# A change to a kernel

A Trainium2 kernel in raw Bass. Each change is traced through the code before it is run; then its result is given, and at the end why.

## The inputs

From the reference program:

~~~python
kernel_name = 'mk_xattn_seq_d4_seqx_r8_913f70'
~~~

The reference program's inputs, by name, type and shape:

~~~text
x: float32 [4, 512, 128]
ctx_2048: float32 [4, 77, 256]
mask_S_fk1: float32 [512]
mask_S_fk0: float32 [512]
L0_xattn_Wq: float32 [128, 1024]
L0_xattn_Wk: float32 [256, 1024]
L0_xattn_Wv: float32 [256, 1024]
L0_xattn_Wo: float32 [1024, 128]
L0_xattn_bo: float32 [128]
L0_xattn_token_indices_A: int32 [2]
L0_xattn_token_indices_B: int32 [2]
L1_xattn_wq: float32 [128, 128]
L1_xattn_wk: float32 [256, 32]
L1_xattn_wv: float32 [256, 32]
L1_xattn_wo: float32 [128, 128]
L1_xattn_norm_w: float32 [128]
L2_xattn_Wq: float32 [128, 1024]
L2_xattn_Wk: float32 [256, 1024]
L2_xattn_Wv: float32 [256, 1024]
L2_xattn_Wo: float32 [1024, 128]
L2_xattn_bo: float32 [128]
L2_xattn_token_indices_A: int32 [2]
L2_xattn_token_indices_B: int32 [2]
L3_xattn_Wq: float32 [128, 1024]
L3_xattn_Wk: float32 [256, 1024]
L3_xattn_Wv: float32 [256, 1024]
L3_xattn_Wo: float32 [1024, 128]
L3_xattn_bo: float32 [128]
L3_xattn_token_indices_A: int32 [2]
L3_xattn_token_indices_B: int32 [2]
~~~

## The kernel

This version passes the check below. Parts that the changes do not touch are left out, as marked.

~~~python
from contextlib import ExitStack
import concourse.bass as bass
from concourse import mybir
F32 = mybir.dt.float32
F32R = mybir.dt.float32r
I32 = mybir.dt.int32
ALU = mybir.AluOpType
ACT = mybir.ActivationFunctionType
AX = mybir.AxisListType
LAYERS = 4
BATCH, SEQ, C = 4, 512, 128
KEYS, CTX = 77, 256
HEADS, HDIM = 16, 64
INNER = HEADS * HDIM
P = 128
TILES = BATCH * SEQ // P
TPB = SEQ // P
HK = HEADS * KEYS
BK = BATCH * KEYS
CHUNKS = [(c * P, min(P, HK - c * P)) for c in range((HK + P - 1) // P)]
QUADS = [CHUNKS[0:4], CHUNKS[4:8], CHUNKS[8:10]]
NQ = len(QUADS)
HPB = 4
HALF = 2 * HPB
OUT_PARTS = [(0, 3), (3, 6), (6, 8), (8, 10)]
KC = CTX // P
PAIRS = INNER // P
SUPPRESS = 20.0
RING = 4
MARKED = 4
NORM_W, SCALE, MEAN, EPS, BO = range(5)
TURN_BANK, OUT_BANK = 4, 7
def now(*steps):
    return [(step, n, 0) for step, n in steps]
def ahead(*steps):
    return [(step, n, 1) for step, n in steps]
def tile_step(s, *beside):
    steps = [("scores", s + 3)] if s + 3 < TILES else []
    steps += [("normalise", s + 1)] if 0 <= s + 1 < TILES else []
    steps += [("shift", s + 3)] if s + 3 < TILES else []
    steps += [("exp", s + 2)] if 0 <= s + 2 < TILES else []
    steps += [("residual", s // TPB - 2)] if s >= 8 and s % TPB == 0 else []
    steps += list(beside)
    steps += [("turn", s)] if s >= 0 else []
    steps += [("output", s - TPB)] if s >= TPB else []
    steps += [("split", s // TPB - 2)] if s >= 8 and s % TPB == 1 else []
    return steps
REST = ahead(*tile_step(-3, ("norm", 0), ("w", 0), ("w", 1)), *tile_step(-2, ("w", 2), ("w", 3), ("w", 4)),
             *tile_step(-1, ("w", 5), ("w", 6), ("w", 7)))
FIRST = (ahead(("scale", 0), ("turn_w", 0), ("kv", 0), ("kv", 1), ("m", 0))
         + [x for c in range(1, PAIRS)
            for x in (ahead(("kv", c + 1)) if c < PAIRS - 1 else []) + ahead(("m", c))
            + (ahead(("turn_x", c - 3)) if 3 <= c < 3 + BATCH else [])]
         + REST)
TILE_STEPS = [x for s in range(13) for x in tile_step(s, *([("vw", s)] if s < BATCH else []))]
LAYER = (
    now(*TILE_STEPS) + ahead(("scale", 0)) + now(*tile_step(13)) + ahead(("turn_w", 0))
    + now(*tile_step(14)) + ahead(("kv", 0)) + now(*tile_step(15)) + ahead(("kv", 1))
    + now(("residual", 2)) + ahead(("m", 0), ("kv", 2)) + now(("output", 12)) + ahead(("m", 1), ("kv", 3))
    + now(("split", 2), ("output", 13)) + ahead(("m", 2), ("kv", 4)) + now(("output", 14))
    + ahead(("m", 3), ("kv", 5)) + now(("output", 15)) + ahead(("m", 4), ("kv", 6))
    + now(("residual", 3)) + ahead(("m", 5), ("kv", 7)) + now(("split", 3)) + ahead(("m", 6), ("m", 7)) + REST)
LAST = now(*[x for x in TILE_STEPS if x[0] != "split"]) + now(
    *[x for s in (13, 14, 15) for x in tile_step(s) if x[0] != "split"],
    ("residual", 2), ("final", 0), ("output", 12), ("output", 13), ("final", 1), ("output", 14), ("final", 2),
    ("output", 15), ("residual", 3), ("final", 3))
def build(nc, x, ctx, wq, wk, wv, wo, vectors, idx, ranks, out):
    with ExitStack() as stack:
        def sb(name, shape, dt=F32):
            return stack.enter_context(nc.sbuf_tensor(name, shape, dt))
        def sem(name):
            return stack.enter_context(nc.semaphore(name))
        ps = stack.enter_context(nc.psum_tensor("ps", [P, 8, 512], F32))
        vectors_sb = sb("vectors_sb", [P, P + 5 * LAYERS + 2 * TPB])
        ident_sb = vectors_sb[:, 0:P]
        small_sb = vectors_sb[:, P:P + 5 * LAYERS].rearrange("p (l n) -> p l n", n=5)
        mask_sb = vectors_sb[:, P + 5 * LAYERS:].rearrange("p (s j) -> p s j", j=TPB)
        x_sb = sb("x_sb", [P, TILES, C])
        xsq = x_sb[:].rearrange("p (b j) c -> p b (j c)", b=BATCH)
        xT = sb("xT", [P, BATCH, SEQ])
        xT_hi = sb("xT_hi", [P, BATCH, SEQ], F32R)
        xT_lo = sb("xT_lo", [P, BATCH, SEQ], F32R)
        ones = sb("ones", [P, 1])
        halfs = sb("halfs", [P, TILES])
        msum = sb("msum", [P, TILES])
        inv = sb("inv", [P, TILES])
        bo_now = sb("bo_now", [P, 1])
        rowscale = sb("rowscale", [P, LAYERS])
        ctx_sb = sb("ctx_sb", [KEYS, BATCH, CTX])
        ctxT = sb("ctxT", [P, KC, BK])
        wq_sb = sb("wq_sb", [P, INNER])
        wk_sb = sb("wk_sb", [P, KC, INNER])
        wv_sb = sb("wv_sb", [P, KC, INNER])
        wo_sb = sb("wo_sb", [P, PAIRS, C])
        wqT = sb("wqT", [P, PAIRS, C])
        m_hi = sb("m_hi", [P, BATCH, HEADS, KEYS], F32R)
        m_lo = sb("m_lo", [P, BATCH, HEADS, KEYS], F32R)
        vwT = sb("vwT", [P, BATCH, HEADS, KEYS])
        kT = vwT[:, 0:2].rearrange("p b h k -> p (b h k)").rearrange("p (c n) -> p c n", n=BK)
        vw = sb("vw", [P, BATCH, len(CHUNKS), C])
        vT = vw[:, 0:2].rearrange("p b c n -> p (b c n)")[:, 0:PAIRS * BK].rearrange("p (c n) -> p c n", n=BK)
        prob = sb("prob", [P, RING, HK])
        mx = sb("mx", [P, RING, HEADS])
        tot = sb("tot", [P, RING, HEADS])
        rec = sb("rec", [P, RING, HEADS])
        pT = sb("pT", [P, 2, len(CHUNKS), SEQ])
# ... lines 107 to 119 left out
        in_place = sb("in_place", [P, LAYERS, 2, MARKED])
        bias_a = sb("bias_a", [P, TPB, MARKED])
        bias = sb("bias", [P, TPB, MARKED])
# ... lines 123 to 127 left out
        idx_sb = sb("idx_sb", [KEYS, LAYERS, 4], I32)
# ... lines 129 to 136 left out
        sides = scratch(LAYERS, 2, P)
        order = sb("order", [KEYS, LAYERS, KEYS])
        s_idx = sem("s_idx")
        s_const = sem("s_const")
        s_ctx = sem("s_ctx")
        s_x = sem("s_x")
        s_wq, s_wk, s_wv, s_wo = sem("s_wq"), sem("s_wk"), sem("s_wv"), sem("s_wo")
# ... lines 144 to 149 left out
        s_order = sem("s_order")
        s_ind_mm = sem("s_ind_mm")
        s_ind = sem("s_ind")
        s_bias = sem("s_bias")
        s_biased = sem("s_biased")
        s_xT_mm, s_xT_act = sem("s_xT_mm"), sem("s_xT_act")
        s_xhi, s_xlo = sem("s_xhi"), sem("s_xlo")
        s_xsq = sem("s_xsq")
        s_norm_mm, s_msum, s_inv = sem("s_norm_mm"), sem("s_msum"), sem("s_inv")
        s_wqs = sem("s_wqs")
        s_wqT_mm, s_wqT_act, s_wqT_dve = sem("s_wqT_mm"), sem("s_wqT_act"), sem("s_wqT_dve")
        s_ctx_mm, s_ctx_act, s_ctx_dve = sem("s_ctx_mm"), sem("s_ctx_act"), sem("s_ctx_dve")
        s_k_mm, s_k = sem("s_k_mm"), sem("s_k")
        s_v_mm, s_v = sem("s_v_mm"), sem("s_v")
        s_m_mm, s_mhi, s_mlo = sem("s_m_mm"), sem("s_mhi"), sem("s_mlo")
# ... lines 165 to 170 left out
        s_pT_mm, s_pT = sem("s_pT_mm"), sem("s_pT")
        s_out = sem("s_out")
        s_bo = sem("s_bo")
        s_biased_out = sem("s_biased_out")
        s_resid = sem("s_resid")
        s_fin_mm, s_fin = sem("s_fin_mm"), sem("s_fin")
        x_dram = x.rearrange("b (t p) c -> p (b t) c", p=P)
        out_dram = out.rearrange("b (t p) c -> p (b t) c", p=P)
        block = stack.enter_context(nc.Block())
        def by_head(ap):
            return ap.rearrange("p (h k) -> p h k", k=KEYS)
        def by_batch(bank):
            return bank[:, 0:BK].rearrange("p (b k) -> p b k", k=KEYS)
        def half_banks(h):
            return ps[:, 2 * h:2 * h + 2, 0:HPB * KEYS].rearrange("p a (h k) -> p a h k", k=KEYS)
        def walk(schedule, l, does):
            for step, n, later in schedule:
                if step in does:
                    does[step](l + later, n)
        def run(engine, does):
            walk(FIRST, -1, does)
            with engine.Fori(0, LAYERS - 1) as l:
                walk(LAYER, l, does)
            walk(LAST, LAYERS - 1, does)
        def first(l):
            return isinstance(l, int) and l == 0
        @block.sync
        def _(sp):
            for l in range(LAYERS):
                if l >= 1:
                    sp.wait_ge(s_wqT_mm, 2 * l)
                    sp.wait_ge(s_w_mm, l * HEADS)
                sp.dma_start(wq_sb[:], wq[l]).then_inc(s_wq, 16)
                sp.dma_start(wk_sb[:], wk[l].rearrange("(k p) n -> p k n", p=P)).then_inc(s_wk, 16)
                sp.dma_start(wv_sb[:], wv[l].rearrange("(k p) n -> p k n", p=P)).then_inc(s_wv, 16)
                if l == 0:
                    sp.dma_start(x_sb[:], x_dram).then_inc(s_x, 16)
                sp.dma_start(wo_sb[:], wo[l].rearrange("(c p) n -> p c n", p=P)).then_inc(s_wo, 16)
            for b in range(BATCH):
                sp.wait_ge(s_fin, b + 1)
                sp.dma_start(out_dram[:, TPB * b:TPB * (b + 1)], x_sb[:, TPB * b:TPB * (b + 1)]).then_inc(s_stored, 16)
            sp.wait_ge(s_stored, 16 * BATCH)
        @block.tensor
        def _(pe):
            pe.wait_ge(s_idx, 32)
            pe.wait_ge(s_marked, 1)
            nc.tensor.matmul(ps[0:KEYS, 4, 0:LAYERS], before_sb, marked, start=True, stop=True)
            nc.tensor.matmul(ps[0:KEYS, 4, LAYERS:2 * LAYERS], upto_sb, marked,
                             start=True, stop=True).then_inc(s_cum_mm, 1)
            pe.wait_ge(s_order, 1)
            for l in range(LAYERS):
                for side in range(2):
                    at = (2 * l + side) * MARKED
                    mm = nc.tensor.matmul(ps[:, 5, at:at + MARKED], sides[:, l, side], order[:, l, 0:MARKED],
                                          start=True, stop=True)
            mm.then_inc(s_ind_mm, 1)
            def turn_w(l, _):
                pe.wait_ge(s_wqs, l + 1)
                if first(l):
                    pe.wait_ge(s_const, 16)
                else:
                    pe.wait_ge(s_shift, l * (2 * TILES) - 1)
                for half in range(2):
                    for i in range(4):
                        c = 4 * half + i
                        mm = nc.tensor.transpose(ps[:, half, i * P:(i + 1) * P], wq_sb[:, c * P:(c + 1) * P], ident_sb)
                    mm.then_inc(s_wqT_mm, 1)
                if first(l):
                    pe.wait_ge(s_ctx, 16)
                else:
                    pe.wait_ge(s_shift, l * (2 * TILES))
                for kc in range(KC):
                    for b in range(BATCH):
                        mm = nc.tensor.matmul(ps[:, 2 + kc, b * KEYS:(b + 1) * KEYS], ctx_sb[:, b, kc * P:(kc + 1) * P],
                                              order[:, l], start=True, stop=True)
                    mm.then_inc(s_ctx_mm, 1)
            def turn_x(_, b):
                if b == 0:
                    pe.wait_ge(s_x, 16)
                    pe.wait_ge(s_ind, 1)
                for j in range(TPB):
                    mm = nc.tensor.transpose(ps[:, 4 + b, j * P:(j + 1) * P], x_sb[:, TPB * b + j], ident_sb)
                mm.then_inc(s_xT_mm, 1)
            def kv(l, c):
                if c == 0:
                    pe.wait_ge(s_wk, (l + 1) * 16)
                    pe.wait_ge(s_ctx_act, l + 1)
                    pe.wait_ge(s_ctx_dve, l + 1)
                    pe.wait_ge(s_wqT_act, l + 1)
                    pe.wait_ge(s_wqT_dve, l + 1)
                else:
                    pe.wait_ge(s_k, l * PAIRS + c)
                for kc in range(KC):
                    mm = nc.tensor.matmul(ps[:, 0, 0:BK], wk_sb[:, kc, c * P:(c + 1) * P], ctxT[:, kc],
                                          start=(kc == 0), stop=(kc == KC - 1))
                mm.then_inc(s_k_mm, 1)
                if c == 0:
                    pe.wait_ge(s_wv, (l + 1) * 16)
                else:
                    pe.wait_ge(s_v, l * PAIRS + c)
                for kc in range(KC):
                    mm = nc.tensor.matmul(ps[:, 1, 0:BK], wv_sb[:, kc, c * P:(c + 1) * P], ctxT[:, kc],
                                          start=(kc == 0), stop=(kc == KC - 1))
                mm.then_inc(s_v_mm, 1)
            def m(l, c):
                pe.wait_ge(s_k, l * PAIRS + (c + 1))
                for h in (2 * c, 2 * c + 1):
                    r = HDIM * (h % 2)
                    if h >= 2:
                        pe.wait_ge(s_mlo, l * HEADS + (h - 1))
                    nc.tensor.matmul(ps[:, 2 + h % 2, 0:BK], wqT[r:r + HDIM, c], kT[r:r + HDIM, c],
                                     start=True, stop=True).then_inc(s_m_mm, 1)
            def w(l, c):
                if c == 0:
                    pe.wait_ge(s_wo, (l + 1) * 16)
                    pe.wait_ge(s_v, l * PAIRS + PAIRS)
                    if first(l):
                        pe.wait_ge(s_xT_act, 4)
                for h in (2 * c, 2 * c + 1):
                    r = HDIM * (h % 2)
                    if h >= 3:
                        pe.wait_ge(s_w, l * HEADS + (h - 2))
                    nc.tensor.matmul(ps[:, TURN_BANK + h % 3, 0:BK], wo_sb[r:r + HDIM, c], vT[r:r + HDIM, c],
                                     start=True, stop=True).then_inc(s_w_mm, 1)
            def norm(l, _):
                pe.wait_ge(s_xsq, (l + 1) * BATCH)
                for t in range(TILES):
                    mm = nc.tensor.matmul(ps[:, OUT_BANK, t:t + 1], xsq[:, t // TPB, (t % TPB) * P:(t % TPB + 1) * P],
                                          ones[:], start=True, stop=True)
                mm.then_inc(s_norm_mm, 1)
            def vw_turn(l, b):
                if b == 0:
                    pe.wait_ge(s_w, l * HEADS + HEADS)
                flat = vwT[:, b].rearrange("p h k -> p (h k)")
                for q, quad in enumerate(QUADS):
                    if b >= 1:
                        pe.wait_ge(s_pT, l * (NQ * TILES) + (NQ * (b - 1) + q + 1))
                    for i, (at, n) in enumerate(quad):
                        mm = nc.tensor.transpose(ps[0:n, TURN_BANK + q, i * P:(i + 1) * P], flat[:, at:at + n],
                                                 ident_sb)
                    mm.then_inc(s_vw_mm, 1)
# ... lines 312 to 331 left out
            def turn(l, t):
                pe.wait_ge(s_prob, l * TILES + (t + 1))
                for q, quad in enumerate(QUADS):
                    n = NQ * t + q
                    if t < BATCH:
                        pe.wait_ge(s_vw, l * (NQ * BATCH) + (n + 1))
                    else:
                        pe.wait_ge(s_pT, l * (NQ * TILES) + (n - 2))
                    for i, (at, rows) in enumerate(quad):
                        mm = nc.tensor.transpose(ps[0:rows, TURN_BANK + q, i * P:(i + 1) * P],
                                                 prob[:, t % RING, at:at + rows], ident_sb)
                    mm.then_inc(s_pT_mm, 1)
            def output(l, part):
                b = part // TPB
                if part % TPB == 0:
                    pe.wait_ge(s_pT, l * (NQ * TILES) + NQ * TPB * (b + 1))
                    if b == 0:
                        pe.wait_ge(s_msum, l + 1)
                    else:
                        pe.wait_ge(s_biased_out, l * BATCH + b)
                for c in range(*OUT_PARTS[part % TPB]):
                    rows = CHUNKS[c][1]
# ... lines 354 to 357 left out
            def final(l, b):
                pe.wait_ge(s_resid, LAYERS * BATCH - BATCH + b + 1)
                pe.wait_ge(s_shift, LAYERS * 2 * TILES)
                for j in range(TPB):
                    mm = nc.tensor.transpose(ps[:, b, j * P:(j + 1) * P], xT[:, b, j * P:(j + 1) * P], ident_sb)
                mm.then_inc(s_fin_mm, 1)
            run(pe, {"turn_x": turn_x, "turn_w": turn_w, "kv": kv, "m": m, "w": w, "norm": norm, "vw": vw_turn,
                     "scores": scores, "turn": turn, "output": output, "final": final})
        @block.scalar
        def _(act):
            act.dma_start(idx_sb[:], idx).then_inc(s_idx, 16)
            act.dma_start(ranks_sb, ranks).then_inc(s_idx, 16)
            act.dma_start(ctx_sb[:], ctx.rearrange("b k d -> k b d")).then_inc(s_ctx, 16)
            act.dma_start(vectors_sb[:], vectors).then_inc(s_const, 16)
            def turn_x(_, b):
                act.wait_ge(s_xT_mm, b + 1)
                nc.scalar.copy(xT[:, b], ps[:, 4 + b]).then_inc(s_xT_act, 1)
                act.wait_ge(s_xT_act, b + 1)
                nc.scalar.copy(xT_hi[:, b], xT[:, b]).then_inc(s_xhi, 1)
            def biased_output(l, b):
                act.wait_ge(s_bo, l + 1)
                act.wait_ge(s_out, l * BATCH + (b + 1))
                nc.scalar.activation(xsq[:, b], ps[:, OUT_BANK], ACT.Identity, bias=bo_now[:]).then_inc(s_biased_out, 1)
            def split(l, b):
                act.wait_ge(s_resid, l * BATCH + (b + 1))
                nc.scalar.copy(xT_hi[:, b], xT[:, b]).then_inc(s_xhi, 1)
            def turn_w(l, _):
                act.wait_ge(s_wqT_mm, l * 2 + 1)
                nc.scalar.copy(wqT[:, 0:4].rearrange("p c n -> p (c n)"), ps[:, 0]).then_inc(s_wqT_act, 1)
                act.wait_ge(s_ctx_mm, l * 2 + 1)
                nc.scalar.copy(ctxT[:, 0], ps[:, 2, 0:BK]).then_inc(s_ctx_act, 1)
            def kv(l, c):
                act.wait_ge(s_k_mm, l * PAIRS + (c + 1))
                nc.scalar.copy(kT[:, c], ps[:, 0, 0:BK]).then_inc(s_k, 1)
            def m(l, c):
                for h in (2 * c, 2 * c + 1):
                    act.wait_ge(s_m_mm, l * HEADS + (h + 1))
                    nc.scalar.copy(m_hi[:, :, h], by_batch(ps[:, 2 + h % 2])).then_inc(s_mhi, 1)
            def w(l, c):
                for h in (2 * c, 2 * c + 1):
                    act.wait_ge(s_w_mm, l * HEADS + (h + 1))
                    nc.scalar.copy(vwT[:, :, h], by_batch(ps[:, TURN_BANK + h % 3])).then_inc(s_w, 1)
            def keep_vw(l, b):
                for q in range(NQ):
                    act.wait_ge(s_vw_mm, l * (NQ * BATCH) + (NQ * b + q + 1))
                    copy_quad(nc.scalar.copy, vw[:, b], q, ps[:, TURN_BANK + q]).then_inc(s_vw, 1)
            def exp(l, t):
                if t == 0:
                    act.wait_ge(s_inv, l + 1)
                act.wait_ge(s_shift, l * (2 * TILES) + 2 * (t + 1))
                nc.scalar.activation(prob[:, t % RING], prob[:, t % RING], ACT.Exp, scale=inv[:, t:t + 1]
                                     ).then_inc(s_exp, 1)
# ... lines 410 to 420 left out
            def final(l, b):
                if b % 2 == 0:
                    act.wait_ge(s_fin_mm, b + 1)
                    if b:
                        act.wait_ge(s_fin, b)
                    nc.scalar.copy(x_sb[:, TPB * b:TPB * (b + 1)].rearrange("p t c -> p (t c)"), ps[:, b]).then_inc(s_fin, 1)
            run(act, {"turn_x": turn_x, "turn_w": turn_w, "kv": kv, "m": m, "w": w, "vw": keep_vw, "exp": exp,
                      "turn": keep_pT, "residual": biased_output, "split": split, "final": final})
        @block.vector
        def _(dve):
            done = [0]
            def chain(ins):
                done[0] += 1
                ins.then_inc(s_setup, 1)
                dve.wait_ge(s_setup, done[0])
# ... lines 436 to 455 left out
            for l in range(LAYERS):
                last = nc.vector.tensor_scalar(order[:, l], keys_sb, slot[:, 2, l:l + 1], None, ALU.is_equal)
            last.then_inc(s_order, 1)
            dve.wait_ge(s_const, 16)
            nc.vector.tensor_tensor(rowscale[:], small_sb[:, :, NORM_W], small_sb[:, :, SCALE], ALU.mult).then_inc(s_ready, 1)
            chain(nc.vector.tensor_scalar(side_bias[:], mask_sb, 1.0, SUPPRESS, ALU.subtract, ALU.mult))
            dve.wait_ge(s_ind_mm, 1)
            nc.vector.tensor_copy(in_place[:].rearrange("p l s j -> p (l s j)"), ps[:, 5, 0:LAYERS * 2 * MARKED]
                                  ).then_inc(s_ind, 1)
            dve.wait_ge(s_ind, 1)
            def token_bias(l):
                wide = [P, TPB, MARKED]
                for side, to in ((0, bias_a), (1, bias)):
                    last = nc.vector.tensor_tensor(to[:], side_bias[:, side].unsqueeze(2).to_broadcast(wide),
                                                   in_place[:, bass.ds(l, 1), side].to_broadcast(wide), ALU.mult)
                last.then_inc(s_bias, 1)
                dve.wait_ge(s_bias, l * 2 + 1)
                nc.vector.tensor_tensor(bias[:], bias[:], bias_a[:], ALU.add).then_inc(s_bias, 1)
            def scale_wq(l, _):
                dve.wait_ge(s_wq, (l + 1) * 16)
                if first(l):
                    dve.wait_ge(s_ready, 1)
                nc.vector.tensor_scalar(wq_sb[:], wq_sb[:], rowscale[:, bass.ds(l, 1)], None, ALU.mult).then_inc(s_wqs, 1)
                token_bias(l)
            def turn_w(l, _):
                dve.wait_ge(s_wqT_mm, l * 2 + 2)
                nc.vector.tensor_copy(wqT[:, 4:8].rearrange("p c n -> p (c n)"), ps[:, 1]).then_inc(s_wqT_dve, 1)
                dve.wait_ge(s_ctx_mm, l * 2 + 2)
                nc.vector.tensor_copy(ctxT[:, 1], ps[:, 3, 0:BK]).then_inc(s_ctx_dve, 1)
            def kv(l, c):
                dve.wait_ge(s_v_mm, l * PAIRS + (c + 1))
                nc.vector.tensor_copy(vT[:, c], ps[:, 1, 0:BK]).then_inc(s_v, 1)
            def m(l, c):
                for h in (2 * c, 2 * c + 1):
                    dve.wait_ge(s_mhi, l * HEADS + (h + 1))
                    nc.vector.tensor_tensor(m_lo[:, :, h], by_batch(ps[:, 2 + h % 2]), m_hi[:, :, h].bitcast(F32),
                                            ALU.subtract).then_inc(s_mlo, 1)
            def norm(l, _):
                dve.wait_ge(s_norm_mm, l + 1)
                nc.vector.tensor_scalar(msum[:], ps[:, OUT_BANK, 0:TILES], small_sb[:, bass.ds(l, 1), MEAN],
                                        small_sb[:, bass.ds(l, 1), EPS], ALU.mult, ALU.add).then_inc(s_msum, 1)
                nc.vector.tensor_copy(bo_now[:], small_sb[:, bass.ds(l, 1), BO]).then_inc(s_bo, 1)
            def add_bias(l, t):
                if t == 0:
                    dve.wait_ge(s_bias, l * 2 + 2)
                for half in range(2):
                    dve.wait_ge(s_scores, l * (2 * TILES) + (2 * t + half + 1))
                    places = half_banks(half)[:, :, :, 0:MARKED]
                    nc.vector.tensor_tensor(places, places, bias[:, t % TPB].unsqueeze(1).unsqueeze(1).to_broadcast(
                        [P, 2, HPB, MARKED]), ALU.add).then_inc(s_biased, 1)
# ... lines 506 to 520 left out
            def denominators(l, t):
                dve.wait_ge(s_exp, l * TILES + (t + 1))
                nc.vector.tensor_reduce(tot[:, t % RING], by_head(prob[:, t % RING]), AX.X, ALU.add).then_inc(s_sum, 1)
            def reciprocals(l, t):
                dve.wait_ge(s_sum, l * TILES + (t + 1))
                nc.vector.reciprocal(rec[:, t % RING], tot[:, t % RING]).then_inc(s_rec, 1)
            def final(l, b):
                if b % 2:
                    dve.wait_ge(s_fin_mm, b + 1)
                    dve.wait_ge(s_fin, b)
                    nc.vector.tensor_copy(x_sb[:, TPB * b:TPB * (b + 1)].rearrange("p t c -> p (t c)"), ps[:, b]
                                          ).then_inc(s_fin, 1)
            run(dve, {"scale": scale_wq, "turn_w": turn_w, "kv": kv, "m": m, "norm": norm, "scores": add_bias,
                      "shift": shift, "exp": denominators, "normalise": reciprocals, "final": final})
        @block.gpsimd
        def _(pool):
            nc.gpsimd.memset(ones[:], 1.0)
            nc.gpsimd.memset(halfs[:], -0.5).then_inc(s_half, 1)
            pool.wait_ge(s_half, 1)
            def turn_x(_, b):
                pool.wait_ge(s_xhi, b + 1)
                nc.gpsimd.tensor_tensor(xT_lo[:, b], xT[:, b], xT_hi[:, b].bitcast(F32), ALU.subtract).then_inc(s_xlo, 1)
                nc.gpsimd.tensor_tensor(xsq[:, b], xT[:, b], xT[:, b], ALU.mult).then_inc(s_xsq, 1)
            def residual(l, b):
                pool.wait_ge(s_biased_out, l * BATCH + (b + 1))
                nc.gpsimd.tensor_tensor(xT[:, b], xT[:, b], xsq[:, b], ALU.add).then_inc(s_resid, 1)
            def split(l, b):
                pool.wait_ge(s_resid, l * BATCH + (b + 1))
                nc.gpsimd.tensor_tensor(xsq[:, b], xT[:, b], xT[:, b], ALU.mult).then_inc(s_xsq, 1)
                pool.wait_ge(s_xhi, (l + 1) * BATCH + (b + 1))
                nc.gpsimd.tensor_tensor(xT_lo[:, b], xT[:, b], xT_hi[:, b].bitcast(F32), ALU.subtract).then_inc(s_xlo, 1)
            def norm(l, _):
                pool.wait_ge(s_msum, l + 1)
                nc.gpsimd.tensor_tensor(inv[:], msum[:], halfs[:], ALU.pow).then_inc(s_inv, 1)
            def normalise(l, t):
                pool.wait_ge(s_rec, l * TILES + (t + 1))
                nc.gpsimd.tensor_tensor(by_head(prob[:, t % RING]), by_head(prob[:, t % RING]),
                                        rec[:, t % RING].unsqueeze(2).to_broadcast([P, HEADS, KEYS]),
                                        ALU.mult).then_inc(s_prob, 1)
            run(pool, {"turn_x": turn_x, "normalise": normalise, "residual": residual, "split": split, "norm": norm})
def copy_quad(copy, dst, q, bank):
    full = [c for c in range(4 * q, min(4 * q + 4, len(CHUNKS))) if CHUNKS[c][1] == P]
    last = copy(dst[:, full[0]:full[-1] + 1], bank[:, 0:len(full) * P].rearrange("p (c n) -> p c n", n=P))
    for c in range(4 * q + len(full), min(4 * q + 4, len(CHUNKS))):
        rows, at = CHUNKS[c][1], (c - 4 * q) * P
        last = copy(dst[0:rows, c], bank[0:rows, at:at + P])
    return last
def lay_out(inputs):
    import numpy as np
    def heads64(w, axis):
        shape = list(w.shape)
        shape[axis:axis + 1] = [HEADS, HDIM]
        full = np.zeros(shape, w.dtype)
        small = list(w.shape)
        small[axis:axis + 1] = [HEADS, w.shape[axis] // HEADS]
        at = [slice(None)] * len(shape)
        at[axis + 1] = slice(0, w.shape[axis] // HEADS)
        full[tuple(at)] = w.reshape(small)
        shape = list(w.shape)
        shape[axis] = INNER
        return full.reshape(shape)
    def repeated(w):
        kv = 4
        d = w.shape[1] // kv
        return np.repeat(w.reshape(w.shape[0], kv, d), HEADS // kv, axis=1).reshape(w.shape[0], HEADS * d)
    big = ("L0_xattn_", "L2_xattn_", "L3_xattn_")
    a = {k: np.asarray(v) for k, v in inputs.items()}
    def stack(name, one):
        return np.stack([a[big[0] + name], one, a[big[1] + name], a[big[2] + name]])
# ... lines 590 to 594 left out
    zeros, ones = np.zeros((C,), np.float32), np.ones((C,), np.float32)
# ... lines 596 to 601 left out
    rows = [np.concatenate([a[name + "token_indices_A"], a[name + "token_indices_B"]] if name else [none, none])
            for name in ("L0_xattn_", None, "L2_xattn_", "L3_xattn_")]
# ... lines 604 to 606 left out
    at = np.arange(KEYS, dtype=np.float32)
# ... lines 608 to 610 left out
def kernel(**inputs):
# ... lines 612 to 616 left out
    for name, value in lay_out(inputs).items():
        value = np.ascontiguousarray(value)
        arrays[f"in_{name}"] = value
        aps[name] = nc.dram_tensor(f"in_{name}", value.shape, mybir.dt.from_np(value.dtype), kind="ExternalInput").ap()
    out = nc.dram_tensor("out_x", (BATCH, SEQ, C), F32, kind="ExternalOutput").ap()
# ... lines 622 to 625 left out
~~~

## The check

Each version is built for the chip and then run in the instruction-level simulator with its race detector on. The run must end, and the outputs must be finite and agree with the reference within bounds. A version can fail by a data race, a semaphore race, a deadlock, NaN or inf, wrong values, a read of memory that it has not written, or a refusal by the build. The simulator fills memory that was never written with NaN and refuses most reads of bytes that still belong to an earlier tile.

## Change 1, to the kernel above

~~~diff
--- before.py
+++ after.py
@@ -29,7 +29,7 @@
 RING = 4
 MARKED = 4
 NORM_W, SCALE, MEAN, EPS, BO = range(5)
-TURN_BANK, OUT_BANK = 4, 7
+TURN_BANK, OUT_BANK, SUMS_BANK, SUMS_AT = 4, 7, 3, 512 - TILES
 def now(*steps):
     return [(step, n, 0) for step, n in steps]
 def ahead(*steps):
@@ -47,27 +47,31 @@
     return steps
 REST = ahead(*tile_step(-3, ("norm", 0), ("w", 0), ("w", 1)), *tile_step(-2, ("w", 2), ("w", 3), ("w", 4)),
              *tile_step(-1, ("w", 5), ("w", 6), ("w", 7)))
-FIRST = (ahead(("scale", 0), ("turn_w", 0), ("kv", 0), ("kv", 1), ("m", 0))
-         + [x for c in range(1, PAIRS)
-            for x in (ahead(("kv", c + 1)) if c < PAIRS - 1 else []) + ahead(("m", c))
-            + (ahead(("turn_x", c - 3)) if 3 <= c < 3 + BATCH else [])]
-         + REST)
-TILE_STEPS = [x for s in range(13) for x in tile_step(s, *([("vw", s)] if s < BATCH else []))]
+FIRST = ahead(("scale", 0), ("split_w", 0), ("split_w", 1), ("turn_w", 0), ("split_w", 2), ("split_w", 3), ("kv", 0), ("kv", 1),
+              ("marks", 0), ("bias", 0), ("m", 0), ("kv", 2), ("m", 1), ("turn_x", 0), ("kv", 3), ("m", 2), ("turn_x", 1),
+              ("sums", 0), ("kv", 4), ("m", 3), ("turn_x", 2), ("sums", 1), ("kv", 5), ("m", 4), ("turn_x", 3), ("sums", 2),
+              ("kv", 6), ("m", 5), ("kv", 7), ("sums", 3), ("m", 6), ("m", 7)) + REST
+VW_BESIDE = [[("vw", s)] if s < BATCH else [] for s in range(13)]
+AHEAD_BESIDE = {6: [("split_w", 0)], 7: [("split_w", 1)], 10: [("split_w", 2), ("sums", 0)], 11: [("split_w", 3)]}
 LAYER = (
-    now(*TILE_STEPS) + ahead(("scale", 0)) + now(*tile_step(13)) + ahead(("turn_w", 0))
-    + now(*tile_step(14)) + ahead(("kv", 0)) + now(*tile_step(15)) + ahead(("kv", 1))
+    [x for s in range(13) for x in now(*tile_step(s, *VW_BESIDE[s])) + ahead(*AHEAD_BESIDE.get(s, []))]
+    + ahead(("scale", 0), ("bias", 0)) + now(*tile_step(13)) + ahead(("turn_w", 0))
+    + now(*tile_step(14)) + ahead(("sums", 1), ("kv", 0)) + now(*tile_step(15)) + ahead(("kv", 1))
     + now(("residual", 2)) + ahead(("m", 0), ("kv", 2)) + now(("output", 12)) + ahead(("m", 1), ("kv", 3))
     + now(("split", 2), ("output", 13)) + ahead(("m", 2), ("kv", 4)) + now(("output", 14))
-    + ahead(("m", 3), ("kv", 5)) + now(("output", 15)) + ahead(("m", 4), ("kv", 6))
-    + now(("residual", 3)) + ahead(("m", 5), ("kv", 7)) + now(("split", 3)) + ahead(("m", 6), ("m", 7)) + REST)
-LAST = now(*[x for x in TILE_STEPS if x[0] != "split"]) + now(
-    *[x for s in (13, 14, 15) for x in tile_step(s) if x[0] != "split"],
+    + ahead(("sums", 2), ("m", 3), ("kv", 5)) + now(("output", 15)) + ahead(("m", 4), ("kv", 6))
+    + now(("residual", 3)) + ahead(("m", 5), ("kv", 7)) + now(("split", 3)) + ahead(("m", 6), ("m", 7), ("sums", 3)) + REST)
+LAST = now(
+    *[x for s in range(TILES) for x in tile_step(s, *(VW_BESIDE + [[]] * 3)[s]) if x[0] != "split"],
     ("residual", 2), ("final", 0), ("output", 12), ("output", 13), ("final", 1), ("output", 14), ("final", 2),
     ("output", 15), ("residual", 3), ("final", 3))
 def build(nc, x, ctx, wq, wk, wv, wo, vectors, idx, ranks, out):
     with ExitStack() as stack:
         def sb(name, shape, dt=F32):
             return stack.enter_context(nc.sbuf_tensor(name, shape, dt))
+        def lent(name, shape, dt=F32):
+            with nc.sbuf_tensor(name, shape, dt) as tensor:
+                return tensor
         def sem(name):
             return stack.enter_context(nc.semaphore(name))
         ps = stack.enter_context(nc.psum_tensor("ps", [P, 8, 512], F32))
@@ -75,8 +79,7 @@
         ident_sb = vectors_sb[:, 0:P]
         small_sb = vectors_sb[:, P:P + 5 * LAYERS].rearrange("p (l n) -> p l n", n=5)
         mask_sb = vectors_sb[:, P + 5 * LAYERS:].rearrange("p (s j) -> p s j", j=TPB)
-        x_sb = sb("x_sb", [P, TILES, C])
-        xsq = x_sb[:].rearrange("p (b j) c -> p b (j c)", b=BATCH)
+        xsq = sb("xsq", [P, SEQ])
         xT = sb("xT", [P, BATCH, SEQ])
         xT_hi = sb("xT_hi", [P, BATCH, SEQ], F32R)
         xT_lo = sb("xT_lo", [P, BATCH, SEQ], F32R)
@@ -87,19 +90,27 @@
         bo_now = sb("bo_now", [P, 1])
         rowscale = sb("rowscale", [P, LAYERS])
         ctx_sb = sb("ctx_sb", [KEYS, BATCH, CTX])
-        ctxT = sb("ctxT", [P, KC, BK])
+        ctx_hi = sb("ctx_hi", [P, KC, BK], F32R)
+        ctx_lo = sb("ctx_lo", [P, KC, BK], F32R)
         wq_sb = sb("wq_sb", [P, INNER])
-        wk_sb = sb("wk_sb", [P, KC, INNER])
-        wv_sb = sb("wv_sb", [P, KC, INNER])
+        wk_sb = lent("wk_sb", [P, KC, INNER])
+        wk_lo = sb("wk_lo", [P, KC, INNER], F32R)
+        wv_sb = lent("wv_sb", [P, KC, INNER])
+        wv_lo = sb("wv_lo", [P, KC, INNER], F32R)
+        wv_hi = sb("wv_hi", [P, KC, INNER], F32R)
         wo_sb = sb("wo_sb", [P, PAIRS, C])
-        wqT = sb("wqT", [P, PAIRS, C])
+        wqT = wq_sb[:].rearrange("p (c n) -> p c n", n=C)
         m_hi = sb("m_hi", [P, BATCH, HEADS, KEYS], F32R)
         m_lo = sb("m_lo", [P, BATCH, HEADS, KEYS], F32R)
-        vwT = sb("vwT", [P, BATCH, HEADS, KEYS])
+        vwT = lent("vwT", [P, BATCH, HEADS, KEYS])
         kT = vwT[:, 0:2].rearrange("p b h k -> p (b h k)").rearrange("p (c n) -> p c n", n=BK)
+        sb("kT_place", [P, 2 * HK])
+        wk_hi = sb("wk_hi", [P, KC, INNER], F32R)
+        sb("vwT_end", [P, 2 * HK - KC * INNER])
         vw = sb("vw", [P, BATCH, len(CHUNKS), C])
         vT = vw[:, 0:2].rearrange("p b c n -> p (b c n)")[:, 0:PAIRS * BK].rearrange("p (c n) -> p c n", n=BK)
         prob = sb("prob", [P, RING, HK])
+        x_sb = prob[:, 0:2].rearrange("p r n -> p (r n)")[:, 0:TILES * C].rearrange("p (t c) -> p t c", c=C)
         mx = sb("mx", [P, RING, HEADS])
         tot = sb("tot", [P, RING, HEADS])
         rec = sb("rec", [P, RING, HEADS])
@@ -157,8 +168,9 @@
         s_xsq = sem("s_xsq")
         s_norm_mm, s_msum, s_inv = sem("s_norm_mm"), sem("s_msum"), sem("s_inv")
         s_wqs = sem("s_wqs")
+        s_whi, s_wlo = sem("s_whi"), sem("s_wlo")
         s_wqT_mm, s_wqT_act, s_wqT_dve = sem("s_wqT_mm"), sem("s_wqT_act"), sem("s_wqT_dve")
-        s_ctx_mm, s_ctx_act, s_ctx_dve = sem("s_ctx_mm"), sem("s_ctx_act"), sem("s_ctx_dve")
+        s_ctx_mm, s_ctx_hi, s_ctx_lo = sem("s_ctx_mm"), sem("s_ctx_hi"), sem("s_ctx_lo")
         s_k_mm, s_k = sem("s_k_mm"), sem("s_k")
         s_v_mm, s_v = sem("s_v_mm"), sem("s_v")
         s_m_mm, s_mhi, s_mlo = sem("s_m_mm"), sem("s_mhi"), sem("s_mlo")
@@ -183,6 +195,8 @@
             return bank[:, 0:BK].rearrange("p (b k) -> p b k", k=KEYS)
         def half_banks(h):
             return ps[:, 2 * h:2 * h + 2, 0:HPB * KEYS].rearrange("p a (h k) -> p a h k", k=KEYS)
+        def columns(w, i):
+            return w[i % 2][:, :, i // 2 * (INNER // 2):(i // 2 + 1) * (INNER // 2)]
         def walk(schedule, l, does):
             for step, n, later in schedule:
                 if step in does:
@@ -194,17 +208,20 @@
             walk(LAST, LAYERS - 1, does)
         def first(l):
             return isinstance(l, int) and l == 0
+        def last(l):
+            return isinstance(l, int) and l == LAYERS - 1
         @block.sync
         def _(sp):
+            sp.dma_start(idx_sb[:], idx).then_inc(s_idx, 16)
+            sp.dma_start(vectors_sb[:], vectors).then_inc(s_const, 16)
             for l in range(LAYERS):
                 if l >= 1:
-                    sp.wait_ge(s_wqT_mm, 2 * l)
                     sp.wait_ge(s_w_mm, l * HEADS)
                 sp.dma_start(wq_sb[:], wq[l]).then_inc(s_wq, 16)
                 sp.dma_start(wk_sb[:], wk[l].rearrange("(k p) n -> p k n", p=P)).then_inc(s_wk, 16)
                 sp.dma_start(wv_sb[:], wv[l].rearrange("(k p) n -> p k n", p=P)).then_inc(s_wv, 16)
                 if l == 0:
-                    sp.dma_start(x_sb[:], x_dram).then_inc(s_x, 16)
+                    sp.dma_start(x_sb, x_dram).then_inc(s_x, 16)
                 sp.dma_start(wo_sb[:], wo[l].rearrange("(c p) n -> p c n", p=P)).then_inc(s_wo, 16)
             for b in range(BATCH):
                 sp.wait_ge(s_fin, b + 1)
@@ -217,17 +234,18 @@
             nc.tensor.matmul(ps[0:KEYS, 4, 0:LAYERS], before_sb, marked, start=True, stop=True)
             nc.tensor.matmul(ps[0:KEYS, 4, LAYERS:2 * LAYERS], upto_sb, marked,
                              start=True, stop=True).then_inc(s_cum_mm, 1)
-            pe.wait_ge(s_order, 1)
-            for l in range(LAYERS):
-                for side in range(2):
-                    at = (2 * l + side) * MARKED
-                    mm = nc.tensor.matmul(ps[:, 5, at:at + MARKED], sides[:, l, side], order[:, l, 0:MARKED],
-                                          start=True, stop=True)
-            mm.then_inc(s_ind_mm, 1)
+            def marks(_, n):
+                for l in range(LAYERS):
+                    for side in range(2):
+                        at = (2 * l + side) * MARKED
+                        mm = nc.tensor.matmul(ps[:, 5, at:at + MARKED], sides[:, l, side], order[:, l, 0:MARKED],
+                                              start=True, stop=True)
+                mm.then_inc(s_ind_mm, 1)
             def turn_w(l, _):
                 pe.wait_ge(s_wqs, l + 1)
                 if first(l):
                     pe.wait_ge(s_const, 16)
+                    pe.wait_ge(s_order, 1)
                 else:
                     pe.wait_ge(s_shift, l * (2 * TILES) - 1)
                 for half in range(2):
@@ -252,26 +270,27 @@
                     mm = nc.tensor.transpose(ps[:, 4 + b, j * P:(j + 1) * P], x_sb[:, TPB * b + j], ident_sb)
                 mm.then_inc(s_xT_mm, 1)
             def kv(l, c):
+                halves = [(0, 0), (0, 1), (1, 0)]
+                def product(bank, w):
+                    passes = [(w[i][:, kc, c * P:(c + 1) * P], (ctx_hi, ctx_lo)[k][:, kc])
+                              for kc in range(KC) for i, k in halves]
+                    for n, (weights, context) in enumerate(passes):
+                        mm = nc.tensor.matmul(bank, weights, context, start=(n == 0), stop=(n == len(passes) - 1))
+                    return mm
+                if c % 4 == 0:
+                    pe.wait_ge(s_wlo, l * 4 + (c // 4 * 2 + 1))
                 if c == 0:
-                    pe.wait_ge(s_wk, (l + 1) * 16)
-                    pe.wait_ge(s_ctx_act, l + 1)
-                    pe.wait_ge(s_ctx_dve, l + 1)
+                    pe.wait_ge(s_ctx_lo, l + 1)
                     pe.wait_ge(s_wqT_act, l + 1)
                     pe.wait_ge(s_wqT_dve, l + 1)
                 else:
                     pe.wait_ge(s_k, l * PAIRS + c)
-                for kc in range(KC):
-                    mm = nc.tensor.matmul(ps[:, 0, 0:BK], wk_sb[:, kc, c * P:(c + 1) * P], ctxT[:, kc],
-                                          start=(kc == 0), stop=(kc == KC - 1))
-                mm.then_inc(s_k_mm, 1)
-                if c == 0:
-                    pe.wait_ge(s_wv, (l + 1) * 16)
-                else:
+                product(ps[:, 0, 0:BK], (wk_hi, wk_lo)).then_inc(s_k_mm, 1)
+                if c % 4 == 0:
+                    pe.wait_ge(s_wlo, l * 4 + (c // 4 * 2 + 2))
+                if c >= 1:
                     pe.wait_ge(s_v, l * PAIRS + c)
-                for kc in range(KC):
-                    mm = nc.tensor.matmul(ps[:, 1, 0:BK], wv_sb[:, kc, c * P:(c + 1) * P], ctxT[:, kc],
-                                          start=(kc == 0), stop=(kc == KC - 1))
-                mm.then_inc(s_v_mm, 1)
+                product(ps[:, 1, 0:BK], (wv_hi, wv_lo)).then_inc(s_v_mm, 1)
             def m(l, c):
                 pe.wait_ge(s_k, l * PAIRS + (c + 1))
                 for h in (2 * c, 2 * c + 1):
@@ -292,11 +311,14 @@
                         pe.wait_ge(s_w, l * HEADS + (h - 2))
                     nc.tensor.matmul(ps[:, TURN_BANK + h % 3, 0:BK], wo_sb[r:r + HDIM, c], vT[r:r + HDIM, c],
                                      start=True, stop=True).then_inc(s_w_mm, 1)
-            def norm(l, _):
-                pe.wait_ge(s_xsq, (l + 1) * BATCH)
-                for t in range(TILES):
-                    mm = nc.tensor.matmul(ps[:, OUT_BANK, t:t + 1], xsq[:, t // TPB, (t % TPB) * P:(t % TPB + 1) * P],
-                                          ones[:], start=True, stop=True)
+            def sums(l, b):
+                pe.wait_ge(s_xsq, l * BATCH + (b + 1))
+                if b == 0 and not first(l):
+                    pe.wait_ge(s_msum, l)
+                for j in range(TPB):
+                    at = SUMS_AT + TPB * b + j
+                    mm = nc.tensor.matmul(ps[:, SUMS_BANK, at:at + 1], xsq[:, j * P:(j + 1) * P], ones[:],
+                                          start=True, stop=True)
                 mm.then_inc(s_norm_mm, 1)
             def vw_turn(l, b):
                 if b == 0:
@@ -346,7 +368,7 @@
                 if part % TPB == 0:
                     pe.wait_ge(s_pT, l * (NQ * TILES) + NQ * TPB * (b + 1))
                     if b == 0:
-                        pe.wait_ge(s_msum, l + 1)
+                        pe.wait_ge(s_inv, l + 1)
                     else:
                         pe.wait_ge(s_biased_out, l * BATCH + b)
                 for c in range(*OUT_PARTS[part % TPB]):
@@ -361,14 +383,12 @@
                 for j in range(TPB):
                     mm = nc.tensor.transpose(ps[:, b, j * P:(j + 1) * P], xT[:, b, j * P:(j + 1) * P], ident_sb)
                 mm.then_inc(s_fin_mm, 1)
-            run(pe, {"turn_x": turn_x, "turn_w": turn_w, "kv": kv, "m": m, "w": w, "norm": norm, "vw": vw_turn,
+            run(pe, {"marks": marks, "turn_x": turn_x, "turn_w": turn_w, "kv": kv, "m": m, "w": w, "sums": sums, "vw": vw_turn,
                      "scores": scores, "turn": turn, "output": output, "final": final})
         @block.scalar
         def _(act):
-            act.dma_start(idx_sb[:], idx).then_inc(s_idx, 16)
             act.dma_start(ranks_sb, ranks).then_inc(s_idx, 16)
             act.dma_start(ctx_sb[:], ctx.rearrange("b k d -> k b d")).then_inc(s_ctx, 16)
-            act.dma_start(vectors_sb[:], vectors).then_inc(s_const, 16)
             def turn_x(_, b):
                 act.wait_ge(s_xT_mm, b + 1)
                 nc.scalar.copy(xT[:, b], ps[:, 4 + b]).then_inc(s_xT_act, 1)
@@ -376,16 +396,23 @@
                 nc.scalar.copy(xT_hi[:, b], xT[:, b]).then_inc(s_xhi, 1)
             def biased_output(l, b):
                 act.wait_ge(s_bo, l + 1)
+                if b >= 1 and last(l):
+                    act.wait_ge(s_resid, l * BATCH + b)
+                elif b >= 1:
+                    act.wait_ge(s_norm_mm, (l + 1) * BATCH + b)
                 act.wait_ge(s_out, l * BATCH + (b + 1))
-                nc.scalar.activation(xsq[:, b], ps[:, OUT_BANK], ACT.Identity, bias=bo_now[:]).then_inc(s_biased_out, 1)
+                nc.scalar.activation(xsq[:], ps[:, OUT_BANK], ACT.Identity, bias=bo_now[:]).then_inc(s_biased_out, 1)
             def split(l, b):
                 act.wait_ge(s_resid, l * BATCH + (b + 1))
                 nc.scalar.copy(xT_hi[:, b], xT[:, b]).then_inc(s_xhi, 1)
+            def split_w(l, i):
+                act.wait_ge(s_wv if i % 2 else s_wk, (l + 1) * 16)
+                nc.scalar.copy(columns((wk_hi, wv_hi), i), columns((wk_sb, wv_sb), i)).then_inc(s_whi, 1)
             def turn_w(l, _):
                 act.wait_ge(s_wqT_mm, l * 2 + 1)
                 nc.scalar.copy(wqT[:, 0:4].rearrange("p c n -> p (c n)"), ps[:, 0]).then_inc(s_wqT_act, 1)
-                act.wait_ge(s_ctx_mm, l * 2 + 1)
-                nc.scalar.copy(ctxT[:, 0], ps[:, 2, 0:BK]).then_inc(s_ctx_act, 1)
+                act.wait_ge(s_ctx_mm, l * 2 + 2)
+                nc.scalar.copy(ctx_hi[:], ps[:, 2:4, 0:BK]).then_inc(s_ctx_hi, 1)
             def kv(l, c):
                 act.wait_ge(s_k_mm, l * PAIRS + (c + 1))
                 nc.scalar.copy(kT[:, c], ps[:, 0, 0:BK]).then_inc(s_k, 1)
@@ -424,7 +451,7 @@
                     if b:
                         act.wait_ge(s_fin, b)
                     nc.scalar.copy(x_sb[:, TPB * b:TPB * (b + 1)].rearrange("p t c -> p (t c)"), ps[:, b]).then_inc(s_fin, 1)
-            run(act, {"turn_x": turn_x, "turn_w": turn_w, "kv": kv, "m": m, "w": w, "vw": keep_vw, "exp": exp,
+            run(act, {"split_w": split_w, "turn_x": turn_x, "turn_w": turn_w, "kv": kv, "m": m, "w": w, "vw": keep_vw, "exp": exp,
                       "turn": keep_pT, "residual": biased_output, "split": split, "final": final})
         @block.vector
         def _(dve):
@@ -459,11 +486,12 @@
             dve.wait_ge(s_const, 16)
             nc.vector.tensor_tensor(rowscale[:], small_sb[:, :, NORM_W], small_sb[:, :, SCALE], ALU.mult).then_inc(s_ready, 1)
             chain(nc.vector.tensor_scalar(side_bias[:], mask_sb, 1.0, SUPPRESS, ALU.subtract, ALU.mult))
-            dve.wait_ge(s_ind_mm, 1)
-            nc.vector.tensor_copy(in_place[:].rearrange("p l s j -> p (l s j)"), ps[:, 5, 0:LAYERS * 2 * MARKED]
-                                  ).then_inc(s_ind, 1)
-            dve.wait_ge(s_ind, 1)
-            def token_bias(l):
+            def marks(_, n):
+                dve.wait_ge(s_ind_mm, 1)
+                nc.vector.tensor_copy(in_place[:].rearrange("p l s j -> p (l s j)"), ps[:, 5, 0:LAYERS * 2 * MARKED]
+                                      ).then_inc(s_ind, 1)
+                dve.wait_ge(s_ind, 1)
+            def token_bias(l, _):
                 wide = [P, TPB, MARKED]
                 for side, to in ((0, bias_a), (1, bias)):
                     last = nc.vector.tensor_tensor(to[:], side_bias[:, side].unsqueeze(2).to_broadcast(wide),
@@ -476,12 +504,11 @@
                 if first(l):
                     dve.wait_ge(s_ready, 1)
                 nc.vector.tensor_scalar(wq_sb[:], wq_sb[:], rowscale[:, bass.ds(l, 1)], None, ALU.mult).then_inc(s_wqs, 1)
-                token_bias(l)
             def turn_w(l, _):
                 dve.wait_ge(s_wqT_mm, l * 2 + 2)
                 nc.vector.tensor_copy(wqT[:, 4:8].rearrange("p c n -> p (c n)"), ps[:, 1]).then_inc(s_wqT_dve, 1)
-                dve.wait_ge(s_ctx_mm, l * 2 + 2)
-                nc.vector.tensor_copy(ctxT[:, 1], ps[:, 3, 0:BK]).then_inc(s_ctx_dve, 1)
+                dve.wait_ge(s_ctx_hi, l + 1)
+                nc.vector.tensor_tensor(ctx_lo[:], ps[:, 2:4, 0:BK], ctx_hi[:].bitcast(F32), ALU.subtract).then_inc(s_ctx_lo, 1)
             def kv(l, c):
                 dve.wait_ge(s_v_mm, l * PAIRS + (c + 1))
                 nc.vector.tensor_copy(vT[:, c], ps[:, 1, 0:BK]).then_inc(s_v, 1)
@@ -491,8 +518,8 @@
                     nc.vector.tensor_tensor(m_lo[:, :, h], by_batch(ps[:, 2 + h % 2]), m_hi[:, :, h].bitcast(F32),
                                             ALU.subtract).then_inc(s_mlo, 1)
             def norm(l, _):
-                dve.wait_ge(s_norm_mm, l + 1)
-                nc.vector.tensor_scalar(msum[:], ps[:, OUT_BANK, 0:TILES], small_sb[:, bass.ds(l, 1), MEAN],
+                dve.wait_ge(s_norm_mm, l * BATCH + BATCH)
+                nc.vector.tensor_scalar(msum[:], ps[:, SUMS_BANK, SUMS_AT:SUMS_AT + TILES], small_sb[:, bass.ds(l, 1), MEAN],
                                         small_sb[:, bass.ds(l, 1), EPS], ALU.mult, ALU.add).then_inc(s_msum, 1)
                 nc.vector.tensor_copy(bo_now[:], small_sb[:, bass.ds(l, 1), BO]).then_inc(s_bo, 1)
             def add_bias(l, t):
@@ -530,7 +557,7 @@
                     dve.wait_ge(s_fin, b)
                     nc.vector.tensor_copy(x_sb[:, TPB * b:TPB * (b + 1)].rearrange("p t c -> p (t c)"), ps[:, b]
                                           ).then_inc(s_fin, 1)
-            run(dve, {"scale": scale_wq, "turn_w": turn_w, "kv": kv, "m": m, "norm": norm, "scores": add_bias,
+            run(dve, {"marks": marks, "bias": token_bias, "scale": scale_wq, "turn_w": turn_w, "kv": kv, "m": m, "norm": norm, "scores": add_bias,
                       "shift": shift, "exp": denominators, "normalise": reciprocals, "final": final})
         @block.gpsimd
         def _(pool):
@@ -540,13 +567,19 @@
             def turn_x(_, b):
                 pool.wait_ge(s_xhi, b + 1)
                 nc.gpsimd.tensor_tensor(xT_lo[:, b], xT[:, b], xT_hi[:, b].bitcast(F32), ALU.subtract).then_inc(s_xlo, 1)
-                nc.gpsimd.tensor_tensor(xsq[:, b], xT[:, b], xT[:, b], ALU.mult).then_inc(s_xsq, 1)
+                if b >= 1:
+                    pool.wait_ge(s_norm_mm, b)
+                nc.gpsimd.tensor_tensor(xsq[:], xT[:, b], xT[:, b], ALU.mult).then_inc(s_xsq, 1)
+            def split_w(l, i):
+                pool.wait_ge(s_whi, l * 4 + (i + 1))
+                nc.gpsimd.tensor_tensor(columns((wk_lo, wv_lo), i), columns((wk_sb, wv_sb), i),
+                                        columns((wk_hi, wv_hi), i).bitcast(F32), ALU.subtract).then_inc(s_wlo, 1)
             def residual(l, b):
                 pool.wait_ge(s_biased_out, l * BATCH + (b + 1))
-                nc.gpsimd.tensor_tensor(xT[:, b], xT[:, b], xsq[:, b], ALU.add).then_inc(s_resid, 1)
+                nc.gpsimd.tensor_tensor(xT[:, b], xT[:, b], xsq[:], ALU.add).then_inc(s_resid, 1)
             def split(l, b):
                 pool.wait_ge(s_resid, l * BATCH + (b + 1))
-                nc.gpsimd.tensor_tensor(xsq[:, b], xT[:, b], xT[:, b], ALU.mult).then_inc(s_xsq, 1)
+                nc.gpsimd.tensor_tensor(xsq[:], xT[:, b], xT[:, b], ALU.mult).then_inc(s_xsq, 1)
                 pool.wait_ge(s_xhi, (l + 1) * BATCH + (b + 1))
                 nc.gpsimd.tensor_tensor(xT_lo[:, b], xT[:, b], xT_hi[:, b].bitcast(F32), ALU.subtract).then_inc(s_xlo, 1)
             def norm(l, _):
@@ -557,7 +590,7 @@
                 nc.gpsimd.tensor_tensor(by_head(prob[:, t % RING]), by_head(prob[:, t % RING]),
                                         rec[:, t % RING].unsqueeze(2).to_broadcast([P, HEADS, KEYS]),
                                         ALU.mult).then_inc(s_prob, 1)
-            run(pool, {"turn_x": turn_x, "normalise": normalise, "residual": residual, "split": split, "norm": norm})
+            run(pool, {"split_w": split_w, "turn_x": turn_x, "normalise": normalise, "residual": residual, "split": split, "norm": norm})
 def copy_quad(copy, dst, q, bank):
     full = [c for c in range(4 * q, min(4 * q + 4, len(CHUNKS))) if CHUNKS[c][1] == P]
     last = copy(dst[:, full[0]:full[-1] + 1], bank[:, 0:len(full) * P].rearrange("p (c n) -> p c n", n=P))
~~~

### Trace

1. Hunks in order.
- Constants: `SUMS_BANK` 3, `SUMS_AT` 496.
- Schedules: new steps `split_w`, `marks`, `bias`, `sums`.
- `lent`: allocates an SBUF tensor and frees it at once.
- `xsq` becomes [P, 512]; `ctx_hi/lo`, `wk_hi/lo`, `wv_hi/lo` (F32R) are new; `wk_sb`, `wv_sb`, `vwT` are lent; `wqT` views `wq_sb`; `x_sb` views `prob`.
- Semaphores `s_whi`, `s_wlo`, `s_ctx_hi`, `s_ctx_lo`; helpers `columns`, `last`.
- Sync: takes the `idx` and `vectors` DMAs, drops `wait_ge(s_wqT_mm, 2 * l)`.
- PE: `marks`, six-pass `kv`, `sums` into bank 3, `output` waits on `s_inv`.
- ACT: waits in `biased_output`, `split_w`, one copy of banks 2:4 into `ctx_hi`.
- DVE: `marks`, `token_bias` as a step, `ctx_lo`, `norm` reads bank 3.
- Pool: `split_w`, single `xsq`.

2. SBUF space, bytes per partition. Old printed total: vectors 624, x_sb 8192, xT×3 24576, small 216, ctx_sb 4096, ctxT 2464, wq 4096, wk/wv 16384, wo 4096, wqT 4096, m_hi/lo 39424, vwT 19712, vw 20480, prob 19712, mx/tot/rec 768, pT 40960: 209896. Change: −8192 +2048 (xsq) +2464 (second ctx) −4096 (wqT) +8192 (`wv_hi`); `wk_lo`, `wv_lo` replace `wk_sb`, `wv_sb`; 9856 + 8192 + 1664 = 19712 replaces `vwT`. Net +416, total 210312. The Trainium skill, SBUF — State Buffer, gives about 208 KiB (212992) usable. The scratch lines are left out, so the remaining margin cannot be formed.

3. Overlays. The sizes show the layout: `wk_sb` over `wk_lo`, `wv_sb` over `wv_lo`, and `wk_hi` at elements 2464–4511 of `vwT`, inside batches 2 and 3. `kT` is elements 0–2463 and misses `wk_hi`. Pool `split_w` reads `wk_sb` columns and writes the same columns of `wk_lo`, elementwise, after `s_whi`.
- Is `vwT` written over `wk_hi` too early? ACT `w` waits on `s_w_mm`; PE `w(0)` waits `s_v >= l*8+8`, after all `kv`.
- Is `wk_hi` of layer l+1 written too early? `split_w 0` stands after tile 6; ACT has by then waited `s_vw_mm` for batch 3 in `keep_vw` at tile 3, so the reads of `vwT` are complete.
- DMA over `wk_lo`: `sp.wait_ge(s_w_mm, l * HEADS)` follows `s_v`, hence every `kv` matmul.
- The bytes are now written under two names. The check words its refusal for tiles; what it does for freed raw tensors is not in the printed lines, and this remains a risk on every schedule.

4. `split_w` counts. i=0: wk columns 0:512, i=1: wv 0:512, i=2: wk 512:1024, i=3: wv 512:1024. `kv` c=0 waits `s_wlo >= 4l+1` then `4l+2`; c=4 waits `4l+3`, `4l+4`, and reads columns 512:640. For l=1: 5, 6, 7, 8, produced at tiles 6, 7, 10, 11, before `kv 0` at tile 14. The `s_wk` increments cannot mix: DMA l+1 waits on `s_w_mm`, behind `s_wlo`, `s_whi` and ACT's wait on `s_wk`.

5. `wqT` over `wq_sb`. ACT writes columns 0:512 at `s_wqT_mm >= 2l+1`; half 0 read exactly c=0..3, columns 0:512, and half 1 reads 512:1024. DVE writes 512:1024 at `2l+2`. The next `wq` DMA must follow `m(7)`, which reads `wqT`. `s_w_mm` reaches 16l on a `w` matmul issued after `m(7)`; the Trainium skill, PSUM — Partial Sum Buffer, states that matmuls complete in program order. That covers the removed wait.

6. `x_sb` over `prob` slots 0–1 (2048 of 2464 elements). First prob write is `shift 0` in REST, after `scores`, which PE issues after `turn_x 3`; `shift` and `scores` are left out. At the end, ACT `final 0` writes elements 0–511, slot 0 (tile 12). It waits `s_fin_mm >= 1`, and PE `final 0` is issued after `turn 15`, itself behind `s_prob >= 64`. All ring users are done.

7. Banks 2:4 for the context. ACT reads both after `s_ctx_mm >= 2l+2`; DVE reads after `s_ctx_hi`. PE `kv(0)` waits `s_ctx_lo >= l+1`, before `m 0` rewrites bank 2. `marks` writes bank 5; `turn_x(0)` waits `s_ind`, before `turn_x 1` reuses bank 5. `s_order` is waited in `turn_w`, ahead of `marks`.

8. Single `xsq`. FIRST: Pool b=1 waits `s_norm_mm >= 1`, given by `sums 0`, which waits `s_xsq >= 1`. In LAYER l=0: `residual 1` (tile 12) waits `s_norm_mm >= 5`, given by `sums 0` of layer 1 at tile 10; `residual 2` waits 6 (`sums 1`, tile 14); `residual 3` waits 7 (`sums 2`). `residual 0` at tile 8 waits `s_bo`, which DVE raises after `s_norm_mm >= 4`. Last layer waits `s_resid >= 12+b`. PE `sums 2` needs Pool `split 2`, which needs `output 11`, issued earlier: no cycle. DVE `norm` waits 4l+4: 4, 8, 12, 16, all reached.

9. `sums` in bank 3, columns 496:512. `half_banks(1)` covers banks 2:4, columns 0:308, and `m` uses bank 3 for odd heads, columns 0:308. The data ranges are disjoint, so the sums survive: `start=True` clears bits, not data, and `sums` never falls inside an accumulation group of bank 3 on PE. Is bank 3 free of other engines when `sums` writes?
- FIRST order: `m 2`, `turn_x 1`, `sums 0`. `m 2` head 5 writes bank 3 and raises `s_m_mm` to 6. ACT copies `ps[:, 3]` at `s_m_mm >= 6`; DVE reads it at `s_mhi >= 6`. PE `sums(0, 0)` waits only `s_xsq >= 1`; that comes from Pool after `s_xhi >= 1`, raised by ACT `turn_x 0`, which stands before ACT `m 2`. `turn_x(1)` has no wait. Nothing orders the `sums` write against those two reads.
- `sums 1` follows `m 3` (head 7) with `s_xsq >= 2`, tied to ACT `turn_x 1`, before ACT `m 3`. Same gap.
- LAYER: `sums 3` follows `m 7`; `s_xsq` comes from `split 3`, before ACT `m 6`. Head 15 is read from bank 3 unordered against it.
- `sums 0` at tile 10 follows `scores 13`; DVE `add_bias` and `shift` work on banks 2:4 with no printed wait from `sums` on them.
- DVE `norm` reads bank 3 and stands after DVE `scores 0`; PE `scores 1` waits are left out.
The Trainium skill, PSUM — Partial Sum Buffer, states that two engines on one bank and quadrant collide even at different columns. All accesses span 128 partitions. In the old code the sums went to bank 7, which no `m` or score step touches.

10. `output` b=0 now waits `s_inv >= l+1`, which follows `s_msum`; bank 7's last reader, `biased_output(l-1, 3)`, precedes `s_resid`, `split 3`, `sums 3`, `s_msum`. Covered.

11. Weighing. Counts, waits and byte-level overlaps close; no deadlock appears. The printed lines leave `sums` writing bank 3 unordered against ACT and DVE reads of that bank, first at `sums 0` in FIRST, on every schedule. The columns are disjoint, so a detector that compared bytes only would not report it, and the version could pass; the check names bank conflicts as races. The overlays of step 3 could be refused earlier, but that rests on unseen behaviour. The forecast is a PSUM bank conflict on bank 3.

Verdict before the run: it fails with a data race (chance of passing: 40 in 100).

### Result

The version failed with a data race.

~~~text
PsumBankConflict: PSUM bank conflict (core 0): PE WRITE(ps) and the earlier Activation READ(ps) both use PSUM bank 3, partitions 0-31, and nothing orders them: the earlier instruction is Activation instruction #20 and engine PE is only synchronized with Activation instructions through #17.
Prior Instruction I-2040 : ACT TensorCopy wait:S[s_m_mm]>=6 out=[dt.float32r@m_hi_set+385:[[4928, 128], [1232, 4], [1, 77]]] in=[dt.float32@ps_set+1536:[[4096, 128], [1, 308]]]  update:S[s_mhi]++1
Current Instruction I-200 :  PE Matmult wait:S[s_xsq]>=1 out=[dt.float32@ps_set+2032:[[4096, 128], [1, 1]]] in=[dt.float32@ones_set:[[1, 128], [1, 1]], dt.float32@xsq_set:[[512, 128], [1, 128]]] start_tensor_calc=True stop_tensor_calc=True tile_size=(128, 128) tile_position=(0, 0) 
~~~

## Trying a fix

Step 9 found it: `sums 0` in FIRST, waiting only `s_xsq >= 1`, writes bank 3 while ACT reads head 5 after `s_m_mm >= 6`. Each `sums` needs the bank's last reader, and the write after `norm` needs `s_msum`. Waits keep the early sums in bank 3.

~~~diff
--- before.py
+++ after.py
@@ -306,4 +306,6 @@
                     if first(l):
                         pe.wait_ge(s_xT_act, 4)
+                if c == 1:
+                    pe.wait_ge(s_msum, l + 1)
                 for h in (2 * c, 2 * c + 1):
                     r = HDIM * (h % 2)
@@ -314,6 +316,13 @@
             def sums(l, b):
                 pe.wait_ge(s_xsq, l * BATCH + (b + 1))
-                if b == 0 and not first(l):
+                if first(l):
+                    pe.wait_ge(s_mlo, 2 * (b + 3))
+                elif b == 0:
                     pe.wait_ge(s_msum, l)
+                    pe.wait_ge(s_shift, l * (2 * TILES) - 4)
+                elif b == 1:
+                    pe.wait_ge(s_ctx_lo, l + 1)
+                else:
+                    pe.wait_ge(s_mlo, l * HEADS + (6 if b == 2 else HEADS))
                 for j in range(TPB):
                     at = SUMS_AT + TPB * b + j
~~~

FIRST waits for `s_mlo` 6, 8, 10, 12; LAYER waits for `shift 13`, `ctx_lo`, then heads 5 and 15. Each awaited step depends only on PE work issued earlier, so no cycle appears. `w 1` holds `scores 1` behind the bank 3 read of `norm`. The remaining risks are the left-out `shift` and `scores` lines, the count of `s_shift` within them, and the lent SBUF overlays, which the first fault may have hidden. Chance of passing: 77 in 100.

The patched version passed the check.

The run confirms that the waits, printed and left out together, order every bank 3 pair that the detector follows; the patched version was not run on a chip. It cures the fault: the sums stay in bank 3, one batch at a time. Each `sums` now waits for the last reader of the bank. The count in `l * (2 * TILES) - 4` and the need for the `s_msum` wait in `w` rest on left-out `shift` and `scores` lines; no run tested either hunk alone.

## Why change 1 failed

The rule comes from the Trainium skill, PSUM — Partial Sum Buffer: two engines on one bank and quadrant must be ordered, even at disjoint columns.

Before the change the sums went to bank 7, and the next writer of bank 3 after head 5 was head 7, behind `s_mlo >= 6`.

On a chip (not run), that page gives a `PSUM_COLLISION` error and possibly wrong read data whenever the two accesses overlap in time.

The trace in hindsight. Step 9 decided it: its first bullet names the reported pair and the chain through `s_xsq` and `s_xhi`.

Step 2 is false: "Old printed total … 209896" omits the printed `in_place`, `bias_a`, `bias`, `idx_sb` and `order`, 128 + 64 + 64 + 64 + 1232 = 1552 bytes. The sums are 211448 and 211864, not 209896 and 210312.

Step 11 is false where it says "the check names bank conflicts as races": the check's text names data races and says nothing of banks. The result settles step 11's doubt: for two engines on one PSUM bank and quadrant, the detector reports by bank and quadrant, not by bytes. The patched version keeps all of step 3's overlays and passed, so neither the space nor the lent tensors were refused.

Step 3 inferred the overlay addresses from sizes. Step 6, and step 9's remarks on `sums 0` at tile 10 and on `norm`, rested on left-out `scores` and `shift`.

To carry over. When a matmul output is moved into spare columns of a PSUM bank already in use, list every ACT and DVE access to that bank around the new write and follow the write's waits to each one. Do the same for the engine that reads the moved output, here `norm`, against the next write to the bank. Disjoint columns give no protection between two engines within a bank and quadrant.
